# A change to a kernel

A Trainium2 kernel in Tile. Each change is traced through the code before it is run; then its result is given, and at the end why.

## The inputs

The reference program's inputs, by name, type and shape:

~~~text
x: float32 [6250, 256]
src: int32 [200000]
dst: int32 [200000]
L0_gnn_W: float32 [256, 256]
L0_gnn_b: float32 [256]
L0_mix_Wqkv: float32 [768, 256]
L0_mix_ln1_g: float32 [256]
L0_mix_ln1_b: float32 [256]
L0_mix_W1: float32 [256, 256]
L0_mix_b1: float32 [256]
L0_mix_W2: float32 [256, 256]
L0_mix_b2: float32 [256]
L0_mix_ln2_g: float32 [256]
L0_mix_ln2_b: float32 [256]
L0_ffn_gate_w: float32 [256, 8]
L0_ffn_gate_b: float32 [8]
L0_ffn_w1: float32 [8, 256, 1024]
L0_ffn_b1: float32 [8, 1024]
L0_ffn_w2: float32 [8, 1024, 256]
L0_ffn_b2: float32 [8, 256]
~~~

## The kernel

This version passes the check below. Parts that the changes do not touch are left out, as marked.

~~~python
from contextlib import ExitStack
import concourse.bass as bass
import concourse.tile as tile
from concourse import mybir
from concourse._compat import with_exitstack
F32 = mybir.dt.float32
BF16 = mybir.dt.bfloat16
I32 = mybir.dt.int32
U16 = mybir.dt.uint16
AF = mybir.ActivationFunctionType
OP = mybir.AluOpType
AX = mybir.AxisListType
PSUM = bass.MemoryType.PSUM
DRAM = bass.MemoryType.DRAM
P = 128
N_NODES = 6250
N_EDGES = 200000
D = 256
NB = 49
TAIL = N_NODES - (NB - 1) * P
NT = (N_EDGES + P - 1) // P
LAST = N_EDGES - (NT - 1) * P
NC = (NT + P - 1) // P
SE = 64
LP, LR = 125, 25
LN = 8
SN, ST = 112, 7
SW = 384
TRASH = 6400
AGR = TRASH + P
ND = (NB + 1) // 2
NDC = ND // 5
GN = 6
NG = 22
HID = NB * GN // 2
NGB = NB // 2
EB = 34
NGT = NGB * EB
NGC = (NGT + P - 1) // P
# ... lines 40 to 45 stand in the diff
CAP = 977
SLOTS = N_EXP * CAP
NCT = (CAP + P - 1) // P
EPS = 1e-5
FAR = 1.0e6
@with_exitstack
def graph_block_kernel(
    ctx: ExitStack,
    tc: tile.TileContext,
    x, src, dst, gnn_w, gnn_b, wqkv_t, ln1_g, ln1_b, w1_t, b1_c, w2_t, b2, ln2_g, ln2_b,
    gate_w, gate_b, fw1, fb1_c, fw2, fb2, out,
):
    nc = tc.nc
    V = nc.vector
    def rows(t):
        return P if t < NB - 1 else TAIL
    def node_rows(ap, t0, n):
        r = rows(t0)
        return ap[t0 * P:t0 * P + n * r, :].rearrange("(t p) d -> p t d", p=r)
    fours = [(t, 4) for t in range(0, NB - 1, 4)] + [(NB - 1, 1)]
    twos = [(t, 2) for t in range(0, NB - 1, 2)] + [(NB - 1, 1)]
    const = ctx.enter_context(tc.tile_pool(name="const", bufs=1))
    keep = ctx.enter_context(tc.tile_pool(name="keep", bufs=1))
    dram = ctx.enter_context(tc.tile_pool(name="dram", bufs=1, space=DRAM))
    def iota(pool, shape, name, pattern, base=0, mult=0, dtype=F32):
        o = pool.tile(shape, dtype, name=name)
        nc.gpsimd.iota(o, pattern=pattern, base=base, channel_multiplier=mult,
                       allow_small_or_imprecise_dtypes=True)
        return o
    g_dram = dram.tile([N_NODES, 3 * D], BF16, name="g_dram")
    agg = dram.tile([AGR, D], F32, name="agg")
    deg_dram = dram.tile([AGR, 1], F32, name="deg_dram")
    q_dram = dram.tile([len(twos), P, 2, 2 * P], F32, name="q_dram")
    xbuf = dram.tile([SLOTS, ROW], F32, name="xbuf")
    main = ExitStack()
    lists = main.enter_context(tc.tile_pool(name="lists", bufs=1))
    idx = lists.tile([P, NGC * P], I32, name="idx")
    rel = lists.tile([P, NGC * P], F32, name="rel")
    hiT = lists.tile([P, NDC, 2, 5 * NG], F32, name="hiT")
    loT = lists.tile([P, NDC, 2, 5 * NG], F32, name="loT")
    big = main.enter_context(tc.tile_pool(name="big", bufs=1))
    xs3 = big.tile([P, NB, 3 * D], BF16, name="xs3")
    xv = xs3.bitcast(F32)
    wpool = main.enter_context(tc.tile_pool(name="wts", bufs=1))
    mx = main.enter_context(tc.tile_pool(name="mx", bufs=1))
    mps = main.enter_context(tc.tile_pool(name="mmps", bufs=3, space=PSUM))
    early = ExitStack()
    raw = early.enter_context(tc.tile_pool(name="raw", bufs=1, side="right"))
    rwx = ExitStack()
    rw = rwx.enter_context(tc.tile_pool(name="raww", bufs=2, side="right"))
    rps = early.enter_context(tc.tile_pool(name="rawps", bufs=1, space=PSUM))
    kps = early.enter_context(tc.tile_pool(name="kvps", bufs=1, space=PSUM))
    LE = LR * SE
# ... lines 99 to 111 stand in the diff
    V.tensor_scalar(ident, jp, 0.0, None, op0=OP.is_equal)
    identb = const.tile([P, P], BF16, name="identb")
    V.tensor_copy(identb, ident)
    upto = const.tile([P, P], F32, name="upto")
    V.tensor_scalar(upto, jp, 0.0, None, op0=OP.is_ge)
    ones = const.tile([P, P], F32, name="ones")
    V.memset(ones, 1.0)
    pid = iota(const, [P, NB], "pid", [[P, NB]], mult=1)
    valid = const.tile([P, NB], F32, name="valid")
    V.tensor_scalar(valid, pid, float(N_NODES) - 0.5, None, op0=OP.is_lt)
    iota8 = iota(const, [P, N_EXP], "iota8", [[1, N_EXP]])
    iota8p = const.tile([P, N_EXP], F32, name="iota8p")
    V.tensor_scalar(iota8p, iota8, float(N_EXP), None, op0=OP.add)
    rowb = iota(const, [P, P], "rowb", [[1, P]], dtype=BF16)
    hib = iota(const, [P, NB * GN], "hib", [[1, NB * GN]], base=-HID, dtype=BF16)
    nz = SLOTS // P
    blank = raw.tile([P, nz, 2], F32, name="blank")
    V.memset(blank[:, :, 0:1], 0.0)
    V.memset(blank[:, :, 1:2].bitcast(I32), int(FAR))
    zeros = raw.tile([P, D], F32, name="zeros")
    V.memset(zeros, 0.0)
    mv = keep.tile([P, NB, 2], F32, name="mv")
    rstd = keep.tile([P, NB], F32, name="rstd")
    nmr = keep.tile([P, NB], F32, name="nmr")
    dinv = keep.tile([P, NB], F32, name="dinv")
    kvb = keep.tile([P, 2, 132], F32, name="kvb")
    base = keep.tile([P, N_EXP], F32, name="base")
    V.memset(base, 0.0)
    mstat = keep.tile([P, 6, 2], F32, name="mstat")
    V.memset(mstat, 1.0)
    def rsqrt(pool, o, v, add, name, bufs=1):
        r, w = v.shape
        def t(k):
            return pool.tile([P, w], F32, name=f"rs_{k}{name}", tag=f"rs_{k}{name}", bufs=bufs)[:r]
        h, s, y = t("h"), t("s"), t("y")
        V.tensor_scalar(h, v, add, -0.5, op0=OP.add, op1=OP.mult)
        V.tensor_scalar(y.bitcast(I32), h.bitcast(I32), -0.5, float(0x5F3759DF - 2 ** 22 - 2 ** 30),
                        op0=OP.mult, op1=OP.add)
        for k in range(3):
            V.tensor_mul(s, y, y)
            V.tensor_mul(s, s, h)
            V.scalar_tensor_tensor(o if k == 2 else y, s, 1.5, y, op0=OP.add, op1=OP.mult)
    def bank():
        return mps.tile([P, 512], F32, name="mm", tag="mm")
    def pair(tag, bufs, name):
        return mx.tile([P, 2, D], F32, name=name, tag=tag, bufs=bufs)
    def turn(s, r, n):
        tp = bank().rearrange("p (c m) -> p c m", c=2)
        for c in range(2):
# ... lines 161 to 205 stand in the diff
    V.tensor_scalar(p16, p16i, float(LN), None, op0=OP.mult)
    off16 = iota(raw, [P, P], "off16", [[1, P]])
    V.tensor_scalar(off16, off16, p16, None, op0=OP.subtract)
    grp = iota(raw, [P, ST], "grp", [[-16, ST]], mult=1)
# ... lines 210 to 326 stand in the diff
    V.tensor_scalar(selg, pg, pid[:, 0:1], None, op0=OP.is_equal)
    sel5 = raw.tile([P, 5, 5, NG], F32, name="sel5")
    V.memset(sel5, 0.0)
    for b in range(5):
        V.tensor_copy(sel5[:, b, b, :], selg)
    W = 5 * NG
# ... lines 333 to 388 stand in the diff
    gate_s = load_w(gate_w, N_EXP, "gate_s")
    b1_s = wpool.tile([P, 2], F32, name="b1_s")
    nc.sync.dma_start(b1_s, b1_c)
    g1_c = columns(ln1_g, "g1_c")
    be1_c = columns(ln1_b, "be1_c")
    gnn_b_s = spread(gnn_b, wpool, "gnn_b_s")
    ln1_g_s = spread(ln1_g, wpool, "ln1_g_s")
    lb_s = spread(ln1_b, wpool, "lb_s")
# ... lines 397 to 491 stand in the diff
        with tc.tile_pool(name="gp", bufs=1, side="right") as gp:
            def gbank(name, w=P):
                return rps.tile([P, 512], F32, name=name, tag="et_ps", bufs=2)[:, :w]
            di = gp.tile([P, NC, P], I32, name="di")
            si = gp.tile([P, NC, P], I32, name="si")
            nc.gpsimd.iota(di[:, NC - 1, :], pattern=[[1, P]], base=TRASH, channel_multiplier=0)
            V.memset(si[:, NC - 1, :], 0)
            for d, ap in ((di, dst), (si, src)):
                end = (NC - 1) * P * P
                nc.sync.dma_start(d[:, :NC - 1, :], ap[:end].rearrange("(c p e) -> p c e", p=P, e=P))
                w = (N_EDGES - end) // P
                nc.sync.dma_start(d[:w, NC - 1, :], ap[end:end + w * P].rearrange("(p e) -> p e", e=P))
                nc.sync.dma_start(d[w:w + 1, NC - 1, :LAST], ap[end + w * P:].rearrange("(p e) -> p e", p=1))
            nc.sync.dma_start(agg[N_NODES:N_NODES + 2 * P, :].rearrange("(t p) d -> p t d", p=P),
                              zeros.unsqueeze(1).to_broadcast([P, 2, D]))
            nc.sync.dma_start(agg[N_NODES + 2 * P:AGR, :], zeros[:AGR - N_NODES - 2 * P, :])
            trash = gp.tile([P, 1], F32, name="trash")
            V.tensor_scalar(trash, pid[:, 0:1], float(TRASH), None, op0=OP.add)
            dc = gp.tile([P, P], F32, name="dc")
            sc = gp.tile([P, P], I32, name="sc")
            def turned(c):
                for s, o in ((di, dc), (si, sc)):
                    cf = gp.tile([P, P], F32, name="cf", tag="dg")
                    V.tensor_copy(cf, s[:, c, :])
                    ct_ps = gbank("ct_ps")
                    nc.tensor.transpose(ct_ps, cf, ident)
                    V.tensor_copy(o, ct_ps)
            def merged(i):
# ... lines 520 to 528 left out
                V.scalar_tensor_tensor(fore, jp, 0.0, eq, op0=OP.is_lt, op1=OP.mult)
                rep = gp.tile([P, 1], F32, name="rep", tag="rep")
                V.tensor_reduce(rep, fore, AX.X, OP.add)
                V.tensor_scalar(rep, rep, 0.0, None, op0=OP.is_equal)
                to = gp.tile([P, 1], F32, name="to", tag="to")
                V.tensor_scalar(to, cur, trash, rep, op0=OP.subtract, op1=OP.mult)
                V.tensor_scalar(to, to, trash, None, op0=OP.add)
                toi = gp.tile([P, 1], I32, name="toi", tag="toi")
# ... lines 537 to 539 left out
            for c in range(NC):
                turned(c)
                with tc.For_i(0, P, 1) as i:
                    eq, toi = merged(i)
                    ct = gp.tile([P, 1], F32, name="ct", tag="ct")
                    V.tensor_reduce(ct, eq, AX.X, OP.add)
                    nc.gpsimd.indirect_dma_start(
                        out=deg_dram, out_offset=bass.IndirectOffsetOnAxis(ap=toi, axis=0),
                        in_=ct, in_offset=None, compute_op=OP.add)
# ... lines 549 to 555 stand in the diff
                    eq, toi = merged(i)
                    gi = gp.tile([P, 1], I32, name="gi", tag="gi")
                    V.tensor_copy(gi, sc[:, bass.ds(i, 1)])
                    g3 = gp.tile([P, 3 * D], BF16, name="g3", tag="g3")
                    nc.gpsimd.indirect_dma_start(
                        out=g3, out_offset=None, in_=g_dram,
                        in_offset=bass.IndirectOffsetOnAxis(ap=gi, axis=0))
# ... lines 563 to 566 left out
                        nc.tensor.matmul(sp_, eb, g3[:, h * D:(h + 1) * D], start=(h == 0), stop=(h == 2))
                    sm = gp.tile([P, D], F32, name="smg", tag="smg")
                    V.tensor_copy(sm, sp_)
                    nc.gpsimd.indirect_dma_start(
                        out=agg, out_offset=bass.IndirectOffsetOnAxis(ap=toi, axis=0),
                        in_=sm, in_offset=None, compute_op=OP.add)
            for t0, n in fours:
# ... lines 574 to 580 stand in the diff
    with tc.tile_pool(name="ga", bufs=GB, side="right") as ga, \
            tc.tile_pool(name="de", bufs=2, side="right") as de, \
            tc.tile_pool(name="gaps", bufs=2, space=PSUM) as gps, \
            tc.tile_pool(name="deps", bufs=1, space=PSUM) as dps, \
            tc.tile_pool(name="bups", bufs=2, space=PSUM) as bps, \
            tc.manual_schedule():
        sums = {}
        there = set()
        scatters = []
        def put_sum(t, ps):
            gi = t // 2
            if gi not in sums:
                sums[gi] = pair("G", 3, "ag")
            nc.scalar.copy(sums[gi][:, t % 2, :], ps)
# ... lines 595 to 607 left out
        def dense():
# ... lines 609 to 611 left out
            for u in range(ND + 1):
                for p in range(half):
# ... lines 614 to 626 left out
                    if made is not None:
                        uu, pp, oh = made
                        for i in range(2):
                            g = 2 * pp + i
                            w = GN if g < NG - 2 else 4
                            at = GN * g if g < NG - 1 else P - 4
# ... lines 633 to 671 left out
        def small(shape, name, bufs=2, dtype=F32):
# ... lines 673 to 744 left out
            def load(gi):
                if gi < NGR:
                    t0, n = twos[gi]
                    r = rows(t0)
                    xts[gi] = pair("X", 4, "xt")
                    nc.sync.dma_start(xts[gi][:r, :n, :], node_rows(x, t0, n))
                    qs[gi] = pair("Q", 2, "q")
                    nc.sync.dma_start(qs[gi][:, :, :n * r], q_dram[gi, :, :, :n * r])
# ... lines 753 to 816 left out
                    slot = slots[c] = mx.tile([P, 2, ROW], F32, name="slot", tag="slot", bufs=3)
# ... lines 818 to 912 left out
        G, Dn, S = gather(), dense(), rounds()
# ... lines 914 to 1033 left out
~~~

## The check

Each version is built for the chip and then run in the instruction-level simulator with its race detector on. The run must end, and the outputs must be finite and agree with the reference within bounds. A version can fail by a data race, a semaphore race, a deadlock, NaN or inf, wrong values, a read of memory that it has not written, or a refusal by the build. The simulator fills memory that was never written with NaN and refuses most reads of bytes that still belong to an earlier tile. Tile gives a tile its slot at its first write; tiles of one tag take their slots in the order in which the code first writes them, while other ready work may be reordered; a deadlock over slots is found when the kernel is built. The race detector takes semaphore waits and drains, with what follows from them, as order. Queue order serves between TensorE's matmuls and transposes, except in the row-tile case below; on another engine it does not order a compute instruction's write after an earlier compute instruction's read, whatever the distance. It also counts as data races, when nothing orders them, two engines on one PSUM bank and 32-partition quadrant, reads included; two matmuls from different row tiles of one tiling mode into one bank and quadrant; and two Pool instructions in which different Q7 cores both read or both write the same 16 partitions, the cores being counted from each operand's start partition. A wait on an engine's compute instruction covers its earlier compute instructions. Most reads of SBUF or PSUM bytes last written under another tensor's name are refused, padding included.

## Change 1, to the kernel above

~~~diff
--- before.py
+++ after.py
@@ -40,6 +40,8 @@
 GB = 11
 LAG = 8
 SIDE = 0.56
+NX = 6
+FIRST = 1.2
 ROW = 2 * D + 2
 N_EXP = 8
 DFF = 1024
@@ -99,13 +101,21 @@
     dl = raw.tile([LP, LE], I32, name="dl")
     for p0, p1 in ((0, 32), (32, 64), (64, 96), (96, LP)):
         nc.sync.dma_start(dl[p0:p1], dst[p0 * LE:p1 * LE].rearrange("(p e) -> p e", e=LE))
+    V.memset(xv[:, NB - 1, :], 0.0)
+    def load_w(ap, o, name, pool=wpool):
+        w = pool.tile([P, 2, o], F32, name=name)
+        nc.sync.dma_start(w, ap.rearrange("(c p) o -> p c o", p=P))
+        return w
+    def load_x(t0, n):
+        nc.sync.dma_start(xv[:rows(t0), t0:t0 + n, :D], node_rows(x, t0, n))
+    for f in fours[:2]:
+        load_x(*f)
+    wqkv_s = load_w(wqkv_t, 3 * D, "wqkv_s", raw)
+    for f in fours[2:]:
+        load_x(*f)
     nx = raw.tile([LP, 1], I32, name="nx")
     V.memset(nx, 9999)
     nc.sync.dma_start(nx[:LP - 1], dst[LE:].rearrange("(p e) -> p e", e=LE)[:, 0:1])
-    V.memset(xv[:, NB - 1, :], 0.0)
-    for t0, n in fours:
-        r = rows(t0)
-        nc.scalar.dma_start(xv[:r, t0:t0 + n, :D], node_rows(x, t0, n))
     reps = iota(raw, [P, SN * ST], "reps", [[LN, SN * ST]], dtype=mybir.dt.int16)
     jp = iota(const, [P, P], "jp", [[1, P]], mult=-1, dtype=I32)
     ident = const.tile([P, P], F32, name="ident")
@@ -161,45 +171,11 @@
             for i in range(n):
                 nc.tensor.transpose(tp[:, c, i * r:(i + 1) * r], s[:r, i, c * P:(c + 1) * P], ident[:r, :r])
         return tp
-    lastf = raw.tile([LP, LR], F32, name="lastf")
-    V.tensor_copy(lastf, dl[:, SE - 1::SE])
     oneb = raw.tile([P, 1], BF16, name="oneb")
     V.memset(oneb, 1.0)
-    cr_ps = rps.tile([P, 512], F32, name="cr_ps")
-    for g in range(LR):
-        lt = rw.tile([LP, SN * ST], BF16, name="lt", tag="lt", bufs=2)
-        V.tensor_scalar(lt, reps[:LP], lastf[:, g:g + 1], None, op0=OP.is_gt)
-        for k in range(ST):
-            nc.tensor.matmul(cr_ps[:SN, k:k + 1], lt[:, k * SN:(k + 1) * SN], oneb[:LP],
-                             start=(g == 0 and k == 0), stop=(g == LR - 1 and k == ST - 1))
-    at0 = raw.tile([SN, ST], F32, name="at0")
-    V.tensor_scalar(at0, cr_ps[:SN, :ST], float(SE), float(N_EDGES - SW), op0=OP.mult, op1=OP.min)
-    at0i = raw.tile([SN, ST], I32, name="at0i")
-    V.tensor_copy(at0i, at0)
-    one_by_one = (dst.rearrange("(n o) -> n o", o=1), src.rearrange("(n o) -> n o", o=1))
     nodef = iota(raw, [P, LN, ST], "nodef", [[1, LN], [LN * SN, ST]], mult=LN)
     negn = raw.tile([P, LN, ST], F32, name="negn")
     V.tensor_scalar(negn, nodef, -1.0, 0.5, op0=OP.mult, op1=OP.add)
-    cnt = raw.tile([SN, LN, ST], F32, name="cnt")
-    for k in range(ST):
-        er = rw.tile([SN, SW], I32, name="er", tag="er", bufs=3)
-        nc.gpsimd.indirect_dma_start(
-            out=er, out_offset=None, in_=one_by_one[0],
-            in_offset=bass.IndirectOffsetOnAxis(ap=at0i[:, k:k + 1], axis=0))
-        for i in range(LN):
-            if k % 2 == 0:
-                jr = rw.tile([SN, SW], BF16, name="jr", tag="jr", bufs=1)
-                V.tensor_scalar(jr, er, nodef[:SN, i, k:k + 1], None, op0=OP.is_lt, op1=OP.add,
-                                accum_out=cnt[:, i, k:k + 1])
-            else:
-                ja = rw.tile([SN, SW], BF16, name="ja", tag="ja", bufs=1)
-                nc.scalar.activation(ja, er, AF.Sign, bias=negn[:SN, i, k:k + 1],
-                                     accum_out=cnt[:, i, k:k + 1])
-    V.tensor_scalar(cnt[:, :, 1::2], cnt[:, :, 1::2], -0.5, float(SW // 2), op0=OP.mult, op1=OP.add)
-    full = raw.tile([SN, ST], F32, name="full")
-    V.tensor_scalar(full, at0, float(N_EDGES - SW) - 0.5, None, op0=OP.is_lt)
-    V.scalar_tensor_tensor(full, cnt[:, LN - 1, :], float(SW) - 0.5, full, op0=OP.is_ge, op1=OP.mult)
-    V.tensor_tensor(cnt, cnt, at0.unsqueeze(1).to_broadcast([SN, LN, ST]), op=OP.add)
     p16i = iota(raw, [P, 1], "p16i", [[0, 1]], mult=1, dtype=I32)
     V.tensor_scalar(p16i, p16i, 15, None, op0=OP.bitwise_and)
     p16 = raw.tile([P, 1], F32, name="p16")
@@ -210,117 +186,25 @@
     grp2 = raw.tile([P, ST], F32, name="grp2")
     V.tensor_scalar(grp2, grp, 0.0, None, op0=OP.is_ge)
     V.scalar_tensor_tensor(grp, grp, 15.5, grp2, op0=OP.is_lt, op1=OP.mult)
-    mask = raw.tile([SN, LN * ST, ST], F32, name="mask")
-    V.tensor_tensor(mask, cnt.rearrange("p i k -> p (i k)").unsqueeze(2).to_broadcast([SN, LN * ST, ST]),
-                    grp[:SN].unsqueeze(1).to_broadcast([SN, LN * ST, ST]), op=OP.mult)
-    sm_ps = rps.tile([P, 512], F32, name="sm_ps")
-    be_ps = cr_ps[:, 64:64 + NB]
-    for i in range(LN):
-        pick = rw.tile([P, P], F32, name="pick", tag="pick")
-        V.tensor_scalar(pick, off16, float(i), None, op0=OP.is_equal)
-        nc.tensor.matmul(be_ps, pick[:SN], mask[:, i * ST:(i + 1) * ST, :].rearrange("p k c -> p (k c)"),
-                         start=(i == 0), stop=(i == LN - 1))
-    begin = raw.tile([P, NB + 1], F32, name="begin")
-    V.memset(begin[:, NB:], float(N_EDGES))
-    V.tensor_copy(begin[:, :NB], be_ps)
     nxt = raw.tile([P, P], F32, name="nxt")
     V.tensor_scalar(nxt, jp, -1.0, None, op0=OP.is_equal)
     wrap = raw.tile([P, P], F32, name="wrap")
     V.tensor_scalar(wrap, jp, float(P - 1), None, op0=OP.is_equal)
-    nx_ps = sm_ps[:, :NB]
-    nc.tensor.matmul(nx_ps, nxt, begin[:, :NB], start=True, stop=False)
-    nc.tensor.matmul(nx_ps, wrap, begin[:, 1:], start=False, stop=True)
-    deg = raw.tile([P, NB], F32, name="deg")
-    V.tensor_tensor(deg, nx_ps, begin[:, :NB], op=OP.subtract)
-    rsqrt(raw, dinv, deg, 1.0, "d")
-    V.memset(mv, 0.0)
-    for t in range(NB):
-        r = rows(t)
-        six = rw.tile([P, 6], F32, name="six", tag="six", bufs=4)
-        V.bn_stats(six[:r], xv[:r, t, :D])
-        V.bn_aggr(mv[:r, t, :], six[:r])
-    rsqrt(raw, rstd, mv[:, :, 1], EPS, "x")
-    V.scalar_tensor_tensor(nmr, mv[:, :, 0], -1.0, rstd, op0=OP.mult, op1=OP.mult)
-    def four(name):
-        t = mx.tile([P, 2 * ROW], F32, name=name, tag="slot", bufs=3)
-        return t[:, :4 * D].rearrange("p (t d) -> p t d", d=D)
-    def in_parts(t0, n, xs):
-        r = rows(t0)
-        part = [xs3[:r, t0:t0 + n, c * D:(c + 1) * D] for c in range(3)]
-        nc.scalar.copy(part[0], xs[:r, :n, :])
-        rest = four("rest")
-        V.tensor_tensor(rest[:r, :n, :], xs[:r, :n, :], part[0], op=OP.subtract)
-        nc.scalar.copy(part[1], rest[:r, :n, :])
-        V.tensor_tensor(part[2], rest[:r, :n, :], part[1], op=OP.subtract)
-    def graph_rows(load):
-        w = raw.tile([P, NB], F32, name="w", tag="w")
-        V.tensor_mul(w, rstd, dinv)
-        nb = raw.tile([P, NB], F32, name="nb", tag="nb")
-        V.scalar_tensor_tensor(nb, mv[:, :, 0], -1.0, w, op0=OP.mult, op1=OP.mult)
-        for t0, n in fours:
-            r = rows(t0)
-            if load:
-                nc.sync.dma_start(xv[:r, t0:t0 + n, :D], node_rows(x, t0, n))
-            xs = four("xs")
-            for i in range(n):
-                t = t0 + i
-                if i % 2 == 0:
-                    V.tensor_scalar(xs[:r, i, :], xv[:r, t, :D], mv[:r, t, 0:1], w[:r, t:t + 1],
-                                    op0=OP.subtract, op1=OP.mult)
-                else:
-                    nc.scalar.activation(xs[:r, i, :], xv[:r, t, :D], AF.Identity,
-                                         bias=nb[:r, t:t + 1], scale=w[:r, t:t + 1])
-            in_parts(t0, n, xs)
-            nc.sync.dma_start(node_rows(g_dram, t0, n), xs3[:r, t0:t0 + n, :])
-            if load:
-                nc.sync.dma_start(node_rows(agg, t0, n), xs[:r, :n, :])
-    graph_rows(False)
     sel0 = raw.tile([P, P], F32, name="sel0")
     V.tensor_scalar(sel0, ones, pid[:, 0:1], None, op0=OP.mult)
     V.tensor_scalar(sel0, sel0, 0.0, None, op0=OP.is_equal)
-    fb_ps = sm_ps[:, 64:64 + NGB]
-    nc.tensor.matmul(fb_ps, sel0, begin[:, 1:2 * NGB:2], start=True, stop=True)
-    fb = raw.tile([P, NGB], F32, name="fb")
-    V.tensor_copy(fb, fb_ps)
-    fd = raw.tile([P, NGB], F32, name="fd")
-    V.tensor_copy(fd[:, 0:1], fb[:, 0:1])
-    V.tensor_tensor(fd[:, 1:], fb[:, 1:], fb[:, :NGB - 1], op=OP.subtract)
     past = iota(raw, [P, NGC, NGB], "past", [[P, NGC], [-EB, NGB]], mult=1)
     V.tensor_scalar(past, past, 0.0, None, op0=OP.is_ge)
     nth = raw.tile([P, NGC], F32, name="nth")
     V.tensor_reduce(nth, past, AX.X, OP.add)
-    V.tensor_tensor(past, past, fd.unsqueeze(1).to_broadcast([P, NGC, NGB]), op=OP.mult)
-    gst = raw.tile([P, NGC], F32, name="gst")
-    V.tensor_reduce(gst, past, AX.X, OP.add)
     rid = iota(raw, [P, NGC], "rid", [[P, NGC]], mult=1)
     goff = raw.tile([P, NGC], F32, name="goff")
     V.scalar_tensor_tensor(goff, nth, -float(EB), rid, op0=OP.mult, op1=OP.add)
     V.tensor_scalar(goff, goff, float(EB), float(P), op0=OP.add, op1=OP.mult)
-    V.tensor_add(gst, gst, goff)
+    nfirst = raw.tile([P, NGC], F32, name="nfirst")
+    V.tensor_scalar(nfirst, nth, 2.0 * P, -float(P), op0=OP.mult, op1=OP.add)
     gov = raw.tile([P, NGC], F32, name="gov")
     V.tensor_scalar(gov, rid, float(NGT) - 0.5, None, op0=OP.is_lt)
-    V.scalar_tensor_tensor(gov, gst, float(N_EDGES - P) + 0.5, gov, op0=OP.is_gt, op1=OP.mult)
-    gsi = raw.tile([P, NGC], I32, name="gsi")
-    V.tensor_scalar(gsi, gst, float(N_EDGES - P), None, op0=OP.min)
-    nfirst = raw.tile([P, NGC], F32, name="nfirst")
-    V.tensor_scalar(nfirst, nth, 2.0 * P, -float(P), op0=OP.mult, op1=OP.add)
-    for c0 in range(0, NGC, 4):
-        m = min(4, NGC - c0)
-        et = [rps.tile([P, 512], F32, name="et_ps", tag="et_ps", bufs=2) for _ in range(2)]
-        for c in range(c0, c0 + m):
-            for o, a, e, f in zip(("gd", "gs"), one_by_one, et, (nfirst, None)):
-                w = rw.tile([P, P], I32, name=o, tag=o)
-                nc.gpsimd.indirect_dma_start(
-                    out=w, out_offset=None, in_=a,
-                    in_offset=bass.IndirectOffsetOnAxis(ap=gsi[:, c:c + 1], axis=0))
-                wf = w.bitcast(F32)
-                if f is None:
-                    V.tensor_copy(wf, w)
-                else:
-                    V.tensor_scalar(wf, w, f[:, c:c + 1], None, op0=OP.subtract)
-                nc.tensor.transpose(e[:, (c - c0) * P:(c - c0 + 1) * P], wf, ident)
-        for o, e in zip((rel, idx), et):
-            nc.scalar.copy(o[:, c0 * P:(c0 + m) * P], e[:, :m * P])
     pg = iota(raw, [P, NG], "pg", [[GN, NG]])
     V.tensor_scalar(pg[:, NG - 1:], pg[:, NG - 1:], -2.0, None, op0=OP.add)
     selg = raw.tile([P, NG], F32, name="selg")
@@ -333,56 +217,28 @@
     size = raw.tile([P, 1], F32, name="size")
     V.tensor_scalar(size, pid[:, 0:1], float(GN * (NG - 2)) - 0.5, -2.0, op0=OP.is_gt, op1=OP.mult)
     V.tensor_scalar(size, size, float(GN), None, op0=OP.add)
-    picked = []
-    for k, (v, w) in enumerate(((begin, NDC), (pid, NDC), (size, 1))):
-        o = sm_ps[:W, 128 + 16 * k:128 + 16 * k + w]
-        for b in range(5):
-            rhs = v if w == 1 else v[:, 2 * b:NB:10]
-            nc.tensor.matmul(o, sel5[:, b].rearrange("p a g -> p (a g)"), rhs, start=(b == 0), stop=(b == 4))
-        t = raw.tile([P, w], F32, name=f"picked{k}")
-        V.tensor_copy(t[:W], o)
-        picked.append(t)
-    first, node0, gsize = picked
-    ei = raw.tile([P, NDC], I32, name="ei")
-    V.tensor_scalar(ei[:W], first[:W], float(N_EDGES - 2 * P), None, op0=OP.min)
-    vend = raw.tile([P, NDC], F32, name="vend")
-    for c in range(NDC):
-        wd, ws, hs = (rw.tile([P, 2 * P], I32, name=o, tag=o) for o in ("wd", "ws", "hs"))
-        for o, a in zip((wd, ws), one_by_one):
-            nc.gpsimd.indirect_dma_start(
-                out=o[:W], out_offset=None, in_=a,
-                in_offset=bass.IndirectOffsetOnAxis(ap=ei[:W, c:c + 1], axis=0))
-        kf = wd.bitcast(F32)
-        V.tensor_scalar(kf[:W], wd[:W], node0[:W, c:c + 1], None, op0=OP.subtract)
-        vl = rw.tile([P, 2 * P], F32, name="vl", tag="vl")
-        V.tensor_scalar(vl[:W], kf[:W], 0.0, None, op0=OP.is_ge)
-        V.scalar_tensor_tensor(vl[:W], kf[:W], gsize[:W], vl[:W], op0=OP.is_lt, op1=OP.mult)
-        V.tensor_copy(vend[:W, c:c + 1], vl[:W, 2 * P - 1:])
-        V.tensor_scalar(hs[:W], ws[:W], 7, None, op0=OP.arith_shift_right)
-        V.tensor_scalar(ws[:W], ws[:W], P - 1, None, op0=OP.bitwise_and)
-        V.scalar_tensor_tensor(kf[:W], hs[:W], float(GN), kf[:W], op0=OP.mult, op1=OP.add)
-        V.scalar_tensor_tensor(kf[:W], kf[:W], -float(HID + 200), vl[:W], op0=OP.add, op1=OP.mult)
-        V.tensor_scalar(kf[:W], kf[:W], 200.0, None, op0=OP.add)
-        lf = hs.bitcast(F32)
-        V.tensor_copy(lf[:W], ws[:W])
-        for v, o in ((kf, hiT), (lf, loT)):
-            et_ps = rps.tile([P, 512], F32, name="et_ps", tag="et_ps", bufs=2)
-            for h in range(2):
-                nc.tensor.transpose(et_ps[:, h * W:(h + 1) * W], v[:W, h * P:(h + 1) * P], ident[:W, :W])
-            nc.scalar.copy(o[:, c].rearrange("p h g -> p (h g)"), et_ps[:, :2 * W])
-    def load_w(ap, o, name, pool=wpool):
-        w = pool.tile([P, 2, o], F32, name=name)
-        nc.sync.dma_start(w, ap.rearrange("(c p) o -> p c o", p=P))
-        return w
-    def spread(ap, pool, name, n=D, tag=""):
-        w = pool.tile([P, n], F32, name=name, tag=tag or name)
+    hmask = raw.tile([P, 4, 32], F32, name="hmask")
+    nc.gpsimd.iota(hmask, pattern=[[-32, 4], [0, 32]], base=0, channel_multiplier=1,
+                   allow_small_or_imprecise_dtypes=True)
+    hm2 = raw.tile([P, 4, 32], F32, name="hm2")
+    V.tensor_scalar(hm2, hmask, 0.0, None, op0=OP.is_ge)
+    V.scalar_tensor_tensor(hmask, hmask, 31.0, hm2, op0=OP.is_le, op1=OP.mult)
+    vas = []
+    for i in range(2):
+        va = raw.tile([P, 2, 129], F32, name=f"va{i}")
+        V.memset(va[:, :, 128:129], 1.0)
+        vas.append(va)
+    V.memset(mv, 0.0)
+    odd = raw.tile([P, 6], F32, name="odd")
+    V.memset(odd, 0.0)
+    def spread(ap, pool, name, n=D):
+        w = pool.tile([P, n], F32, name=name)
         nc.sync.dma_start(w, bass.AP(tensor=ap.tensor, offset=ap.offset, ap=[[0, P], [1, n]]))
         return w
     def columns(ap, name):
         w = wpool.tile([P, 2], F32, name=name)
         nc.sync.dma_start(w, ap.rearrange("(c p) -> p c", p=P))
         return w
-    wqkv_s = load_w(wqkv_t, 3 * D, "wqkv_s", raw)
     gnn_w_s = load_w(gnn_w, D, "gnn_w_s")
     w1_s = load_w(w1_t, D, "w1_s")
     w2_s = load_w(w2_t, D, "w2_s")
@@ -397,95 +253,364 @@
     ln2_g_s = spread(ln2_g, wpool, "ln2_g_s")
     ln2_b_s = spread(ln2_b, wpool, "ln2_b_s")
     gate_b_s = spread(gate_b, wpool, "gate_b_s", N_EXP)
-    hmask = raw.tile([P, 4, 32], F32, name="hmask")
-    nc.gpsimd.iota(hmask, pattern=[[-32, 4], [0, 32]], base=0, channel_multiplier=1,
-                   allow_small_or_imprecise_dtypes=True)
-    hm2 = raw.tile([P, 4, 32], F32, name="hm2")
-    V.tensor_scalar(hm2, hmask, 0.0, None, op0=OP.is_ge)
-    V.scalar_tensor_tensor(hmask, hmask, 31.0, hm2, op0=OP.is_le, op1=OP.mult)
     b2_s = spread(b2, raw, "b2_s")
-    V.tensor_add(lb_s, lb_s, b2_s)
-    vas = []
-    for i in range(2):
-        va = raw.tile([P, 2, 129], F32, name=f"va{i}")
-        V.memset(va[:, :, 128:129], 1.0)
-        vas.append(va)
     kv_ps = kps.tile([P, 2, 132], F32, name="kv_ps")
+    cr_ps = rps.tile([P, 512], F32, name="cr_ps")
+    sm_ps = rps.tile([P, 512], F32, name="sm_ps")
+    one_by_one = (dst.rearrange("(n o) -> n o", o=1), src.rearrange("(n o) -> n o", o=1))
+    begin = raw.tile([P, NB + 1], F32, name="begin")
+    V.memset(begin[:, NB:], float(N_EDGES))
+    normed_to = [0]
+    def x_stats(t1):
+        while normed_to[0] < t1:
+            next(stats)
+            yield
+    def by_eights():
+        for t0 in range(0, NB, 8):
+            t1 = min(NB, t0 + 8)
+            for t in range(t0, t1):
+                r = rows(t)
+                six = rw.tile([P, 6], F32, name="six", tag="six", bufs=4)
+                V.bn_stats(six[:r], xv[:r, t, :D])
+                V.bn_aggr(mv[:r, t, :], six[:r])
+                yield
+            rsqrt(raw, rstd[:, t0:t1], mv[:, t0:t1, 1], EPS, f"x{t0}")
+            V.scalar_tensor_tensor(nmr[:, t0:t1], mv[:, t0:t1, 0], -1.0, rstd[:, t0:t1], op0=OP.mult, op1=OP.mult)
+            normed_to[0] = t1
+            yield
+    stats = by_eights()
+    def four(name):
+        t = mx.tile([P, 2 * ROW], F32, name=name, tag="slot", bufs=3)
+        return t[:, :4 * D].rearrange("p (t d) -> p t d", d=D)
+    def in_parts(t0, n, xs):
+        r = rows(t0)
+        part = [xs3[:r, t0:t0 + n, c * D:(c + 1) * D] for c in range(3)]
+        nc.scalar.copy(part[0], xs[:r, :n, :])
+        yield
+        rest = four("rest")
+        V.tensor_tensor(rest[:r, :n, :], xs[:r, :n, :], part[0], op=OP.subtract)
+        yield
+        nc.scalar.copy(part[1], rest[:r, :n, :])
+        yield
+        V.tensor_tensor(part[2], rest[:r, :n, :], part[1], op=OP.subtract)
+    def row_weights():
+        w = raw.tile([P, NB], F32, name="w", tag="w")
+        V.tensor_mul(w, rstd, dinv)
+        nb = raw.tile([P, NB], F32, name="nb", tag="nb")
+        V.scalar_tensor_tensor(nb, mv[:, :, 0], -1.0, w, op0=OP.mult, op1=OP.mult)
+        return w, nb
+    def graph_rows(t0, n, w, nb, load):
+        r = rows(t0)
+        if load:
+            nc.sync.dma_start(xv[:r, t0:t0 + n, :D], node_rows(x, t0, n))
+        xs = four("xs")
+        for i in range(n):
+            t = t0 + i
+            if i % 2 == 0:
+                V.tensor_scalar(xs[:r, i, :], xv[:r, t, :D], mv[:r, t, 0:1], w[:r, t:t + 1],
+                                op0=OP.subtract, op1=OP.mult)
+            else:
+                nc.scalar.activation(xs[:r, i, :], xv[:r, t, :D], AF.Identity,
+                                     bias=nb[:r, t:t + 1], scale=w[:r, t:t + 1])
+        yield
+        yield from in_parts(t0, n, xs)
+        nc.sync.dma_start(node_rows(g_dram, t0, n), xs3[:r, t0:t0 + n, :])
+        if load:
+            nc.sync.dma_start(node_rows(agg, t0, n), xs[:r, :n, :])
+        yield
+    def all_of(g):
+        for _ in g:
+            pass
+    found = {}
+    def search():
+        lastf = raw.tile([LP, LR], F32, name="lastf")
+        V.tensor_copy(lastf, dl[:, SE - 1::SE])
+        for g in range(LR):
+            lt = rw.tile([LP, SN * ST], BF16, name="lt", tag="lt", bufs=2)
+            V.tensor_scalar(lt, reps[:LP], lastf[:, g:g + 1], None, op0=OP.is_gt)
+            for k in range(ST):
+                nc.tensor.matmul(cr_ps[:SN, k:k + 1], lt[:, k * SN:(k + 1) * SN], oneb[:LP],
+                                 start=(g == 0 and k == 0), stop=(g == LR - 1 and k == ST - 1))
+            if g % 3 == 2:
+                yield
+        at0 = raw.tile([SN, ST], F32, name="at0")
+        V.tensor_scalar(at0, cr_ps[:SN, :ST], float(SE), float(N_EDGES - SW), op0=OP.mult, op1=OP.min)
+        at0i = raw.tile([SN, ST], I32, name="at0i")
+        V.tensor_copy(at0i, at0)
+        ers = []
+        def window(k):
+            er = rw.tile([SN, SW], I32, name="er", tag="er", bufs=4)
+            nc.gpsimd.indirect_dma_start(
+                out=er, out_offset=None, in_=one_by_one[0],
+                in_offset=bass.IndirectOffsetOnAxis(ap=at0i[:, k:k + 1], axis=0))
+            ers.append(er)
+        for k in range(4):
+            window(k)
+        yield from x_stats(24)
+        cnt = raw.tile([SN, LN, ST], F32, name="cnt")
+        for k in range(0, ST, 2):
+            for i in range(LN):
+                jr = rw.tile([SN, SW], BF16, name="jr", tag="jr", bufs=1)
+                V.tensor_scalar(jr, ers[k], nodef[:SN, i, k:k + 1], None, op0=OP.is_lt, op1=OP.add,
+                                accum_out=cnt[:, i, k:k + 1])
+                if k + 1 < ST:
+                    ja = rw.tile([SN, SW], BF16, name="ja", tag="ja", bufs=1)
+                    nc.scalar.activation(ja, ers[k + 1], AF.Sign, bias=negn[:SN, i, k + 1:k + 2],
+                                         accum_out=cnt[:, i, k + 1:k + 2])
+                if i % 2:
+                    yield
+            for kk in (k + 4, k + 5):
+                if kk < ST:
+                    window(kk)
+        V.tensor_scalar(cnt[:, :, 1::2], cnt[:, :, 1::2], -0.5, float(SW // 2), op0=OP.mult, op1=OP.add)
+        full = found["full"] = raw.tile([SN, ST], F32, name="full")
+        V.tensor_scalar(full, at0, float(N_EDGES - SW) - 0.5, None, op0=OP.is_lt)
+        V.scalar_tensor_tensor(full, cnt[:, LN - 1, :], float(SW) - 0.5, full, op0=OP.is_ge, op1=OP.mult)
+        V.tensor_tensor(cnt, cnt, at0.unsqueeze(1).to_broadcast([SN, LN, ST]), op=OP.add)
+        mask = raw.tile([SN, LN * ST, ST], F32, name="mask")
+        V.tensor_tensor(mask, cnt.rearrange("p i k -> p (i k)").unsqueeze(2).to_broadcast([SN, LN * ST, ST]),
+                        grp[:SN].unsqueeze(1).to_broadcast([SN, LN * ST, ST]), op=OP.mult)
+        be_ps = cr_ps[:, 64:64 + NB]
+        for i in range(LN):
+            pick = rw.tile([P, P], F32, name="pick", tag="pick")
+            V.tensor_scalar(pick, off16, float(i), None, op0=OP.is_equal)
+            nc.tensor.matmul(be_ps, pick[:SN], mask[:, i * ST:(i + 1) * ST, :].rearrange("p k c -> p (k c)"),
+                             start=(i == 0), stop=(i == LN - 1))
+        yield
+        V.tensor_copy(begin[:, :NB], be_ps)
+        nx_ps = sm_ps[:, :NB]
+        nc.tensor.matmul(nx_ps, nxt, begin[:, :NB], start=True, stop=False)
+        nc.tensor.matmul(nx_ps, wrap, begin[:, 1:], start=False, stop=True)
+        yield
+        deg = raw.tile([P, NB], F32, name="deg")
+        V.tensor_tensor(deg, nx_ps, begin[:, :NB], op=OP.subtract)
+        rsqrt(raw, dinv, deg, 1.0, "d")
+        yield
+    def edge_lists():
+        fb_ps = sm_ps[:, 64:64 + NGB]
+        nc.tensor.matmul(fb_ps, sel0, begin[:, 1:2 * NGB:2], start=True, stop=True)
+        fb = raw.tile([P, NGB], F32, name="fb")
+        V.tensor_copy(fb, fb_ps)
+        fd = raw.tile([P, NGB], F32, name="fd")
+        V.tensor_copy(fd[:, 0:1], fb[:, 0:1])
+        V.tensor_tensor(fd[:, 1:], fb[:, 1:], fb[:, :NGB - 1], op=OP.subtract)
+        V.tensor_tensor(past, past, fd.unsqueeze(1).to_broadcast([P, NGC, NGB]), op=OP.mult)
+        gst = raw.tile([P, NGC], F32, name="gst")
+        V.tensor_reduce(gst, past, AX.X, OP.add)
+        V.tensor_add(gst, gst, goff)
+        V.scalar_tensor_tensor(gov, gst, float(N_EDGES - P) + 0.5, gov, op0=OP.is_gt, op1=OP.mult)
+        gsi = raw.tile([P, NGC], I32, name="gsi")
+        V.tensor_scalar(gsi, gst, float(N_EDGES - P), None, op0=OP.min)
+        picked = []
+        for k, (v, w) in enumerate(((begin, NDC), (pid, NDC), (size, 1))):
+            o = sm_ps[:W, 128 + 16 * k:128 + 16 * k + w]
+            for b in range(5):
+                rhs = v if w == 1 else v[:, 2 * b:NB:10]
+                nc.tensor.matmul(o, sel5[:, b].rearrange("p a g -> p (a g)"), rhs, start=(b == 0), stop=(b == 4))
+            t = raw.tile([P, w], F32, name=f"picked{k}")
+            V.tensor_copy(t[:W], o)
+            picked.append(t)
+        first, node0, gsize = picked
+        ei = raw.tile([P, NDC], I32, name="ei")
+        V.tensor_scalar(ei[:W], first[:W], float(N_EDGES - 2 * P), None, op0=OP.min)
+        yield
+        def gathered(c):
+            return [rw.tile([P, P], I32, name=o, tag=o) for o in ("gd", "gs")]
+        def fetch(tiles, r, at):
+            for w, a in zip(tiles, one_by_one):
+                nc.gpsimd.indirect_dma_start(out=w[:r], out_offset=None, in_=a,
+                                             in_offset=bass.IndirectOffsetOnAxis(ap=at, axis=0))
+        got = {}
+        def ask(c):
+            if c < NGC:
+                got[c] = [rw.tile([P, P], I32, name=o, tag=o) for o in ("gd", "gs")]
+                fetch(got[c], P, gsi[:, c:c + 1])
+            elif c < NGC + NDC:
+                d = c - NGC
+                got[c] = [rw.tile([P, 2 * P], I32, name=o, tag=o) for o in ("wd", "ws")]
+                fetch(got[c], W, ei[:W, d:d + 1])
+        vend = found["vend"] = raw.tile([P, NDC], F32, name="vend")
+        ask(0)
+        ask(1)
+        yield
+        yield
+        et = None
+        for c in range(NGC):
+            if c % 4 == 0:
+                et = [rps.tile([P, 512], F32, name="et_ps", tag="et_ps", bufs=2) for _ in range(2)]
+            gd, gs = got.pop(c)
+            gf, gf2 = gd.bitcast(F32), gs.bitcast(F32)
+            V.tensor_scalar(gf, gd, nfirst[:, c:c + 1], None, op0=OP.subtract)
+            V.tensor_copy(gf2, gs)
+            yield
+            for e, w in zip(et, (gf, gf2)):
+                nc.tensor.transpose(e[:, c % 4 * P:(c % 4 + 1) * P], w, ident)
+            ask(c + 2)
+            yield
+            if c % 4 == 3 or c == NGC - 1:
+                for o, e in zip((rel, idx), et):
+                    nc.scalar.copy(o[:, (c - c % 4) * P:(c + 1) * P], e[:, :(c % 4 + 1) * P])
+                yield
+        for c in range(NDC):
+            wd, ws = got.pop(NGC + c)
+            hs = rw.tile([P, 2 * P], I32, name="hs", tag="hs")
+            kf = wd.bitcast(F32)
+            V.tensor_scalar(kf[:W], wd[:W], node0[:W, c:c + 1], None, op0=OP.subtract)
+            vl = rw.tile([P, 2 * P], F32, name="vl", tag="vl", bufs=1)
+            V.tensor_scalar(vl[:W], kf[:W], 0.0, None, op0=OP.is_ge)
+            V.scalar_tensor_tensor(vl[:W], kf[:W], gsize[:W], vl[:W], op0=OP.is_lt, op1=OP.mult)
+            V.tensor_copy(vend[:W, c:c + 1], vl[:W, 2 * P - 1:])
+            yield
+            V.tensor_scalar(hs[:W], ws[:W], 7, None, op0=OP.arith_shift_right)
+            V.tensor_scalar(ws[:W], ws[:W], P - 1, None, op0=OP.bitwise_and)
+            V.scalar_tensor_tensor(kf[:W], hs[:W], float(GN), kf[:W], op0=OP.mult, op1=OP.add)
+            yield
+            V.scalar_tensor_tensor(kf[:W], kf[:W], -float(HID + 200), vl[:W], op0=OP.add, op1=OP.mult)
+            V.tensor_scalar(kf[:W], kf[:W], 200.0, None, op0=OP.add)
+            lf = hs.bitcast(F32)
+            V.tensor_copy(lf[:W], ws[:W])
+            yield
+            for v, o in ((kf, hiT), (lf, loT)):
+                et_ps = rps.tile([P, 512], F32, name="et_ps", tag="et_ps", bufs=2)
+                for h in range(2):
+                    nc.tensor.transpose(et_ps[:, h * W:(h + 1) * W], v[:W, h * P:(h + 1) * P], ident[:W, :W])
+                nc.scalar.copy(o[:, c].rearrange("p h g -> p (h g)"), et_ps[:, :2 * W])
+            ask(NGC + c + 2)
+            yield
+        V.scalar_tensor_tensor(vend[:W], first[:W], float(N_EDGES - 2 * P) - 0.5, vend[:W], op0=OP.is_lt, op1=OP.mult)
+    def checked():
+        hl = LE // 2
+        for i, w in ((0, hl), (1, hl - 1)):
+            sh = rw.tile([LP, hl], BF16, name="sh", tag="sh", bufs=1)
+            V.tensor_tensor(sh[:, :w], dl[:, i * hl:i * hl + w], dl[:, i * hl + 1:i * hl + w + 1], op=OP.is_gt)
+            if w < hl:
+                V.tensor_tensor(sh[:, w:], dl[:, LE - 1:], nx, op=OP.is_gt)
+            V.tensor_reduce(odd[:LP, 5 * i:5 * i + 1], sh, AX.X, OP.add)
+            yield
+        V.tensor_reduce(odd[:W, 1:2], found["vend"][:W], AX.X, OP.add)
+        V.tensor_reduce(odd[:SN, 2:3], found["full"], AX.X, OP.add)
+        V.tensor_reduce(odd[:, 3:4], gov, AX.X, OP.add)
+        wide = raw.tile([1, NGB], F32, name="wide")
+        V.tensor_tensor(wide, begin[:1, 2:2 * NGB + 1:2], begin[:1, 1:2 * NGB:2], op=OP.subtract)
+        V.tensor_scalar(wide, wide, float(EB * P) + 0.5, None, op0=OP.is_gt)
+        V.tensor_reduce(odd[:1, 4:5], wide, AX.X, OP.add)
+        yield
+    def first_chain():
+        yield from search()
+        yield from x_stats(NB)
+        w, nb = row_weights()
+        lists = edge_lists()
+        live = True
+        for f in fours:
+            for _ in graph_rows(*f, w, nb, False):
+                yield
+                if live:
+                    live = next(lists, "end") != "end"
+        if live:
+            yield from lists
+        yield from checked()
     def blanks(t, n):
         r = min(P, SLOTS - t * P)
         slots = xbuf[t * P:t * P + n * r, :].rearrange("(t p) d -> p t d", p=r)
         for c in range(2):
             nc.sync.dma_start(slots[:, :, c * D:(c + 1) * D], zeros[:r].unsqueeze(1).to_broadcast([r, n, D]))
         nc.sync.dma_start(slots[:, :, 2 * D:], blank[:r, :n, :])
-    def first_pass(gi):
-        t0, n = twos[gi]
-        r = rows(t0)
-        nn = n * r
-        xt = pair("X", 4, "xt")
-        nc.sync.dma_start(xt[:r, :n, :], node_rows(x, t0, n))
-        xn = pair("S", 3, "xn")
-        for i in range(n):
-            nc.scalar.activation(xn[:r, i, :], xt[:r, i, :], AF.Identity,
-                                 bias=nmr[:r, t0 + i:t0 + i + 1], scale=rstd[:r, t0 + i:t0 + i + 1])
-        tp = turn(xn, r, n)
-        xnt = pair("B", 4, "xnt")
-        nc.scalar.copy(xnt[:, :, :nn], tp[:, :, :nn])
-        qp = bank().rearrange("p (c m) -> p c m", c=2)
-        for g in range(2):
-            for c in range(2):
-                nc.tensor.matmul(qp[:, g, :nn], wqkv_s[:, c, g * P:(g + 1) * P], xnt[:, c, :nn],
-                                 start=(c == 0), stop=(c == 1))
-        ex = pair("Q", 2, "ex")
-        nc.scalar.activation(ex[:, :, :nn], qp[:, :, :nn], AF.Exp)
-        re = pair("G", 3, "re")
-        nc.scalar.activation(re[:, :, :nn], qp[:, :, :nn], AF.Relu)
-        V.scalar_tensor_tensor(ex[:, :, :nn], ex[:, :, :nn], 1.0, re[:, :, :nn], op0=OP.min, op1=OP.add)
-        nc.sync.dma_start(q_dram[gi, :, :, :nn], ex[:, :, :nn])
-        for i in range(n):
-            t = t0 + i
-            kp = bank()
-            for c in range(2):
-                nc.tensor.matmul(kp[:r, :], xnt[:, c, i * r:i * r + r], wqkv_s[:, c, D:3 * D],
-                                 start=(c == 0), stop=(c == 1))
-            ek = rw.tile([P, D], F32, name="ek", tag="ek", bufs=1)
-            nc.scalar.activation(ek[:r], kp[:r, :D], AF.Exp)
-            rk = rw.tile([P, D], F32, name="rk", tag="rk", bufs=1)
-            nc.scalar.activation(rk[:r], kp[:r, :D], AF.Relu)
-            va = vas[t % 2]
-            nc.scalar.copy(va[:r, :, 0:128], kp[:r, D:].rearrange("p (g m) -> p g m", g=2))
-            V.scalar_tensor_tensor(ek[:r], ek[:r], 1.0, rk[:r], op0=OP.min, op1=OP.add)
+    def first_passes():
+        NGR = len(twos)
+        xts, xnts = {}, {}
+        late = []
+        def load(gi):
+            if NX <= gi < NGR:
+                t0, n = twos[gi]
+                xts[gi] = pair("X", 4, "xt")
+                nc.sync.dma_start(xts[gi][:rows(t0), :n, :], node_rows(x, t0, n))
+        def normed(gi):
+            t0, n = twos[gi]
+            r = rows(t0)
+            all_of(x_stats(t0 + n))
+            xn = pair("S", 3, "xn")
+            for i in range(n):
+                v = xts[gi][:r, i, :] if gi >= NX else xv[:r, t0 + i, :D]
+                nc.scalar.activation(xn[:r, i, :], v, AF.Identity,
+                                     bias=nmr[:r, t0 + i:t0 + i + 1], scale=rstd[:r, t0 + i:t0 + i + 1])
+            return xn
+        def turned(gi, xn):
+            t0, n = twos[gi]
+            tp = turn(xn, rows(t0), n)
+            xnts[gi] = pair("B", 4, "xnt")
+            nc.scalar.copy(xnts[gi][:, :, :n * rows(t0)], tp[:, :, :n * rows(t0)])
+        def outer(t, r, ek, va):
             for g in range(2):
                 nc.tensor.matmul(kv_ps[:, g, :129], ek[:r, g * P:(g + 1) * P], va[:r, g, :],
                                  start=(t == 0 and g == 0), stop=(t == NB - 1 and g == 1))
-    for gi in range(len(twos)):
-        first_pass(gi)
-        z0, z1 = (nz * k // (len(twos) - 1) for k in (gi, gi + 1))
-        blanks(*((z0, z1 - z0) if gi < len(twos) - 1 else (nz, 1)))
-    for g in range(2):
-        V.tensor_tensor(kvb[:, g, 0:128], kv_ps[:, g, 0:128], hmask.rearrange("p a b -> p (a b)"), op=OP.mult)
-        V.tensor_scalar(kvb[:, g, 128:132], hmask[:, :, 0], kv_ps[:, g, 128:129], None, op0=OP.mult)
-    odd = raw.tile([P, 6], F32, name="odd")
-    V.memset(odd, 0.0)
-    hl = LE // 2
-    for i, w in ((0, hl), (1, hl - 1)):
-        sh = rw.tile([LP, hl], BF16, name="sh", tag="sh", bufs=1)
-        V.tensor_tensor(sh[:, :w], dl[:, i * hl:i * hl + w], dl[:, i * hl + 1:i * hl + w + 1], op=OP.is_gt)
-        if w < hl:
-            V.tensor_tensor(sh[:, w:], dl[:, LE - 1:], nx, op=OP.is_gt)
-        V.tensor_reduce(odd[:LP, 5 * i:5 * i + 1], sh, AX.X, OP.add)
-    V.tensor_reduce(odd[:W, 1:2], vend[:W], AX.X, OP.add)
-    V.tensor_reduce(odd[:SN, 2:3], full, AX.X, OP.add)
-    V.tensor_reduce(odd[:, 3:4], gov, AX.X, OP.add)
-    wide = raw.tile([1, NGB], F32, name="wide")
-    V.tensor_tensor(wide, begin[:1, 2:2 * NGB + 1:2], begin[:1, 1:2 * NGB:2], op=OP.subtract)
-    V.tensor_scalar(wide, wide, float(EB * P) + 0.5, None, op0=OP.is_gt)
-    V.tensor_reduce(odd[:1, 4:5], wide, AX.X, OP.add)
-    odd_ps = sm_ps[:, 192:198]
-    nc.tensor.matmul(odd_ps, ones, odd, start=True, stop=True)
-    bad = raw.tile([1, 1], F32, name="bad")
-    V.tensor_reduce(bad, odd_ps[:1], AX.X, OP.add)
-    badi = raw.tile([1, 1], I32, name="badi")
-    V.tensor_scalar(badi, bad, 0.5, None, op0=OP.is_gt)
+        turned(0, normed(0))
+        yield
+        for gi in range(NGR):
+            t0, n = twos[gi]
+            r = rows(t0)
+            nn = n * r
+            load(gi + 3)
+            xnt = xnts.pop(gi)
+            qp = bank().rearrange("p (c m) -> p c m", c=2)
+            for g in range(2):
+                for c in range(2):
+                    nc.tensor.matmul(qp[:, g, :nn], wqkv_s[:, c, g * P:(g + 1) * P], xnt[:, c, :nn],
+                                     start=(c == 0), stop=(c == 1))
+            ex = pair("Q", 2, "ex")
+            nc.scalar.activation(ex[:, :, :nn], qp[:, :, :nn], AF.Exp)
+            re = pair("G", 3, "re")
+            nc.scalar.activation(re[:, :, :nn], qp[:, :, :nn], AF.Relu)
+            xn = normed(gi + 1) if gi + 1 < NGR else None
+            yield
+            if late:
+                outer(*late.pop())
+            V.scalar_tensor_tensor(ex[:, :, :nn], ex[:, :, :nn], 1.0, re[:, :, :nn], op0=OP.min, op1=OP.add)
+            nc.sync.dma_start(q_dram[gi, :, :, :nn], ex[:, :, :nn])
+            for i in range(n):
+                kp = bank()
+                for c in range(2):
+                    nc.tensor.matmul(kp[:r, :], xnt[:, c, i * r:i * r + r], wqkv_s[:, c, D:3 * D],
+                                     start=(c == 0), stop=(c == 1))
+                ek = rw.tile([P, D], F32, name="ek", tag="ek", bufs=1)
+                nc.scalar.activation(ek[:r], kp[:r, :D], AF.Exp)
+                rk = rw.tile([P, D], F32, name="rk", tag="rk", bufs=1)
+                nc.scalar.activation(rk[:r], kp[:r, :D], AF.Relu)
+                va = vas[i]
+                nc.scalar.copy(va[:r, :, 0:128], kp[:r, D:].rearrange("p (g m) -> p g m", g=2))
+                yield
+                V.scalar_tensor_tensor(ek[:r], ek[:r], 1.0, rk[:r], op0=OP.min, op1=OP.add)
+                if i == 0 and xn is not None:
+                    turned(gi + 1, xn)
+                late.append((t0 + i, r, ek, va))
+                yield
+                if i == 0 and n > 1:
+                    outer(*late.pop())
+            z0, z1 = (nz * k // (NGR - 1) for k in (gi, gi + 1))
+            blanks(*((z0, z1 - z0) if gi < NGR - 1 else (nz, 1)))
+        outer(*late.pop())
+        yield
+    with tc.manual_schedule():
+        all_of(x_stats(8))
+        V.tensor_add(lb_s, lb_s, b2_s)
+        F, C = first_passes(), first_chain()
+        f = c = 0
+        live = [True, True]
+        while any(live):
+            if live[1]:
+                live[1] = next(C, "end") != "end"
+                c += 1
+            while live[0] and (f < FIRST * c or not live[1]):
+                live[0] = next(F, "end") != "end"
+                f += 1
+        for g in range(2):
+            V.tensor_tensor(kvb[:, g, 0:128], kv_ps[:, g, 0:128], hmask.rearrange("p a b -> p (a b)"), op=OP.mult)
+            V.tensor_scalar(kvb[:, g, 128:132], hmask[:, :, 0], kv_ps[:, g, 128:129], None, op0=OP.mult)
+        odd_ps = sm_ps[:, 192:198]
+        nc.tensor.matmul(odd_ps, ones, odd, start=True, stop=True)
+        bad = raw.tile([1, 1], F32, name="bad")
+        V.tensor_reduce(bad, odd_ps[:1], AX.X, OP.add)
+        badi = raw.tile([1, 1], I32, name="badi")
+        V.tensor_scalar(badi, bad, 0.5, None, op0=OP.is_gt)
     rwx.close()
     flag = nc.values_load(badi[0:1, 0:1], min_val=0, max_val=1)
     with tc.If(flag == 1):
@@ -549,7 +674,9 @@
             dg2 = gp.tile([P, AGR // P], F32, name="dg2")
             nc.sync.dma_start(dg2, deg_dram.rearrange("(t p) o -> p (t o)", p=P))
             rsqrt(gp, dinv, dg2[:, :NB], 1.0, "g")
-            graph_rows(True)
+            w, nb = row_weights()
+            for f in fours:
+                all_of(graph_rows(*f, w, nb, True))
             for c in range(NC):
                 turned(c)
                 with tc.For_i(0, P, 1) as i:
@@ -574,7 +701,7 @@
                 r = rows(t0)
                 xs = four("xs")
                 nc.sync.dma_start(xs[:r, :n, :], node_rows(agg, t0, n))
-                in_parts(t0, n, xs)
+                all_of(in_parts(t0, n, xs))
             V.memset(rel, -1.0)
             V.memset(hiT, 400.0)
     early.close()
~~~

### Trace

1. The diff, in order.
- Constants `NX = 6`, `FIRST = 1.2`.
- x loads move from the scalar queue to sync, with `wqkv_s` between them; the memset of `xv[:, NB - 1, :]` moves ahead. Buffer: `xs3`/`xv`.
- The inline search, edge lists and `first_pass` are removed. Input-independent tiles (`nfirst`, `hmask`, `vas`, `odd`, `mv`) come first; `spread` loses `tag`.
- Generators `by_eights`, `search`, `graph_rows`, `edge_lists`, `checked` and `first_passes` are interleaved under `tc.manual_schedule()`. Tags: `er` (3 to 4), `vl` (2 to 1), `gd/gs/wd/ws`, `et_ps`, `slot`, `mm`, `X/S/B/Q/G`.
- `vend` gains a factor on `first`.
- The fallback uses `row_weights` and `all_of(graph_rows(...))`, then `all_of(in_parts(...))`.

2. x loads. `fours[:2]` fills tiles 0 to 7, the rest 8 to 48. The last has 106 rows over a full memset of that tile, and Tile orders the two writes. `all_of(x_stats(8))` reads tiles 0 to 7, written under that storage. `load_w` is defined before its first call, and `wpool` exists by then.

3. Statistics. Two consumers share `stats`. Can `next(stats)` run off the end and raise inside a generator? The guard is `normed_to[0] < t1`; the largest t1 is 49, from `x_stats(NB)` or `twos[24]`, and the group t0=48 sets it to 49. A consumer suspended in `x_stats` tests again when resumed. Group tiles `rs_*x0` to `rs_*x48` have separate tags. `mv` is zeroed on all partitions, so `rstd[:, 48:49]` is finite on rows 106 to 127. Closed.

4. Is `xv` overwritten by `in_parts` before `normed` reads it? A row tile is 1536 bytes in both views, so part writes destroy x. `normed(gi)` uses `xv` for gi 0 to 5, tiles 0 to 11. F takes one step to its first yield, then five per gi, so `normed(5)`, called in trip gi=4, lies in step 22. C needs 8 yields for g=2,5,...,23, then 4*4 in the counting and 3 more: 27 before `graph_rows`, x_stats yields aside. The loop drives f to at least 1.2*27 = 32.4 by then, past step 22. `yield from x_stats(NB)` finishes all statistics before the first overwrite. From gi=6, `load(gi + 3)` at trip 3 writes `xts[6]`, and `normed(6)` reads it in trip 5. The last, `xts[24]`, is loaded in trip 21 and read in trip 23. The order of writer and reader is right.

5. Slots of the first passes. In trip gi, X holds gi+1, gi+2, gi+3: three of four. `xn` is written, then turned at i == 0, under three S slots. `xnt` gi and gi+1 coexist in four B slots. `mm` has 3 banks; each `qp`, `kp`, `tp` has all its readers issued before the next yield, so C never meets a half-used one.
`ek` and `rk` have bufs=1, while `outer` comes late. Does the i=1 `ek` want its slot before the i=0 `outer` is issued? After the i=0 yield, `if i == 0 and n > 1: outer(*late.pop())` comes before the next `ek`. The i=1 entry is consumed by `if late:` in the next trip, before that trip's `ek`. For gi=24 (n=1) the final `outer` takes tile 48. No later reader holds the slot.

6. `kv_ps`. The outer products run in tile order 0,1,2,...,48. Start occurs only for t=0, g=0. The Trainium skill's PSUM page says a first_mm matmul clears the whole bank's bits in its quadrants, and a following matmul without it overwrites where bits are clear. So g=1 overwrites in t=0 and both accumulate afterwards. Interleaved matmuls of C go to `cr_ps`, `sm_ps` and `et_ps`, other banks. `vas[i]` is rewritten only after the outer product that read it was issued; column 128 stays 1.

7. Search. `window(0..3)` fills four `er` slots. After k=0, windows 4 and 5 take the slots of ers[0], ers[1], whose 8 readers each are issued. After k=2, window 6 reuses the slot of ers[2] or ers[3]. k=6 reads ers[6] alone, since k + 1 = 7 is not below ST. `cnt` columns 0..6 are all written. `cr_ps` columns 0..6 are read into `at0` before the `be_ps` group starts in columns 64 to 112 of the bank. `begin`, `nx_ps` and `dinv` precede `row_weights`.

8. Edge lists. NGT=816, NGC=7, NDC=5. `ask(0)`, `ask(1)` use both `gd` and `gs` slots; at c=0 the transposes are issued before `ask(2)` takes the same slot. c=5 and c=6 ask 7 and 8, that is wd/ws for d=0,1. At d=2 the last request is index 11; indices 12 and 13 fall through. The `et` pair is first written at c=0 and copied at c=3, then again at c=4 and copied at c=6: columns 512 to 895 of `rel`, its full 896. The later `et_ps` tiles are each transposed and copied in turn. One `vl` is enough, since the next is written after its last use. `slot` serves only `graph_rows`, with `xs` and `rest` live: two of three.

9. The new `vend` line. A window clamped at N_EDGES - 256 reaches the list's end, so its last valid edge is no overflow. first >= 199744 gives zero; smaller values keep the flag. `found["vend"]` and `found["full"]` are written before `checked` reads them; `first_chain` exhausts `lists` beforehand.

10. Space and banks. PSUM: 3 + 2 + 1 + 1 + 1 = 8 banks, with no added tag. SBUF: `er` adds 1536 bytes, `vl` frees 1024. Normalisation scratch was 3 tiles of 196 bytes padded to 224, and is 18 of 32 plus 3 of 4 padded to 32: 672 both ways. Net growth is 512 bytes; the full total cannot be formed.

11. Engines. `nc.gpsimd` only issues indirect DMAs and SBUF iotas, so it touches no PSUM. Every PSUM reader is VectorE or ScalarE, and a shared bank such as `sm_ps` is one tensor that Tile orders by bank. Whether a left-out line calls `spread` with `tag=` is not shown. In the fallback, `w` and `nb` take their old tags after all first readers, and the changed generators are drained by `all_of`.

12. Weighing. No fault appears on the printed lines. The riskiest new access is `normed` reading `xv` for gi < 6 beside `in_parts`; the step count of the driving loop (step 22 against at least 33) closes it. What remains is the 512 bytes of growth and the unseen callers. The forecast is a pass.

Verdict before the run: it passes the check (chance of passing: 82 in 100).

### Result

The version passed the check.

## Why change 1 passed

A near version read memory that it had not written, or went out of bounds:

~~~text
RuntimeError: Attempt to read data for sbuf tensor nmr_155 (id: 30) accessed memory that's uninitialized
~~~

From that version to this one:

~~~diff
--- before.py
+++ after.py
@@ -264,17 +264,20 @@
     def x_stats(t1):
         while normed_to[0] < t1:
-            t0 = normed_to[0]
-            normed_to[0] = min(NB, t0 + 8)
-            yield from some_stats(t0, normed_to[0])
-    def some_stats(t0, t1):
-        for t in range(t0, t1):
-            r = rows(t)
-            six = rw.tile([P, 6], F32, name="six", tag="six", bufs=4)
-            V.bn_stats(six[:r], xv[:r, t, :D])
-            V.bn_aggr(mv[:r, t, :], six[:r])
-            yield
-        rsqrt(raw, rstd[:, t0:t1], mv[:, t0:t1, 1], EPS, f"x{t0}")
-        V.scalar_tensor_tensor(nmr[:, t0:t1], mv[:, t0:t1, 0], -1.0, rstd[:, t0:t1], op0=OP.mult, op1=OP.mult)
-        yield
+            next(stats)
+            yield
+    def by_eights():
+        for t0 in range(0, NB, 8):
+            t1 = min(NB, t0 + 8)
+            for t in range(t0, t1):
+                r = rows(t)
+                six = rw.tile([P, 6], F32, name="six", tag="six", bufs=4)
+                V.bn_stats(six[:r], xv[:r, t, :D])
+                V.bn_aggr(mv[:r, t, :], six[:r])
+                yield
+            rsqrt(raw, rstd[:, t0:t1], mv[:, t0:t1, 1], EPS, f"x{t0}")
+            V.scalar_tensor_tensor(nmr[:, t0:t1], mv[:, t0:t1, 0], -1.0, rstd[:, t0:t1], op0=OP.mult, op1=OP.mult)
+            normed_to[0] = t1
+            yield
+    stats = by_eights()
     def four(name):
         t = mx.tile([P, 2 * ROW], F32, name=name, tag="slot", bufs=3)
~~~

The riskiest place is `stats`, one producer shared by two interleaved consumers. By code order, `normed` may read `nmr` and `rstd` only after their group of eight is written.

Here `normed_to[0] = t1` follows the `V.scalar_tensor_tensor` that writes `nmr[:, t0:t1]`. If chain C is suspended inside a group, F's `all_of(x_stats(t0 + n))` still sees the old mark. It advances the same generator until the group is written, and C tests the mark again when resumed.

The near version raised `normed_to[0]` before `some_stats` ran, and the yields inside it let F in. Counted with the printed loop, C raises the mark to 16 in its step 9 and writes `nmr[:, 8:16]` only in step 17. F reaches step 17, `normed(4)` for tiles 8 and 9, when c = 14 (16 < 1.2*14). Its guard asks for 10, finds 16 and adds nothing. The activation then takes `nmr[:r, t0 + i:t0 + i + 1]` as bias with no writer yet issued. The message names `nmr` as uninitialized; the exact tile is likely, since the message gives none. Here Tile can order the read only after a write already traced.

On a chip. No chip run of this version is shown, and a pass in the simulator leaves that open.

The trace in hindsight. The forecast was right. Step 3 came nearest: it saw two consumers on `stats` and that a suspended one "tests again when resumed". Its question, though, was only whether the generator runs off its end; it never placed `normed_to[0] = t1` after the `nmr` write. Step 4's order counts hold (step 22 against 33), but they guard `xv`, not `nmr`. Step 8 is false in "`slot` serves only `graph_rows`": the tag also serves `slot = slots[c] = mx.tile(...)` and the fallback's `four("xs")` after the edge loop; two of three holds for this phase. Steps 10 and 11 left the full SBUF total and the unseen `spread` callers open; the build and run settle both.

To carry over. When straight-line code becomes interleaved generators sharing a producer, check that the progress mark is raised only after the last write it promises, and walk the other consumer in at every yield between.
